# A change to a kernel

A Trainium2 kernel in raw Bass. Each change is traced through the code before it is run; then its result is given, and at the end why.

## The inputs

From the reference program:

~~~python
kernel_name = 'mk_gnn_resnorm_d1_gnn_r32_89f8e5'
_drawn_inputs = setup_inputs
def setup_inputs(seed: int=0):
    np.random.seed(seed)
    _w = jnp.asarray
    def _rec_inputs():
        import jax
        import jax.numpy as jnp
        _gk = jax.random.key(seed)
        x = -0.0002117 + 1 * jax.random.normal(jax.random.fold_in(_gk, 1), (10000, 512), jnp.float32)
        src = jax.random.randint(jax.random.fold_in(_gk, 2), (10000,), 0, 10000, jnp.int32)
        dst = jnp.minimum((10000 * jax.random.uniform(jax.random.fold_in(_gk, 3), (10000,)) ** 2.0).astype(jnp.int32), 9999)
        _o = jnp.argsort(dst, stable=True)
        src = src[_o]
        dst = dst[_o]
        return (x, src, dst)
    x, src, dst = _rec_inputs()
    def _L0_gnn_setup():
        import jax, jax.numpy as jnp
        import numpy as np
        from functools import partial
        N_NODES = 50000
        N_EDGES = 5000
        D = 512
        N_LAYERS = 8
        LN_EPS = 1e-05
        def _layer_norm(x, g, b):
            mu = jnp.mean(x, axis=-1, keepdims=True)
            var = jnp.mean(jnp.square(x - mu), axis=-1, keepdims=True)
            return (x - mu) * jax.lax.rsqrt(var + LN_EPS) * g + b
        key = jax.random.key(seed)
        ks = jax.random.split(key, 4)
        features = jax.random.normal(ks[0], (N_NODES, D), dtype=jnp.float32)
        src = jax.random.randint(ks[1], (N_EDGES,), 0, N_NODES, dtype=jnp.int64)
        dst = jax.random.randint(ks[2], (N_EDGES,), 0, N_NODES, dtype=jnp.int64)
        Ws = jax.random.normal(ks[3], (N_LAYERS, D, D), dtype=jnp.float32) * (1.0 / np.sqrt(D))
        bs = jnp.zeros((N_LAYERS, D), dtype=jnp.float32)
        ln_g = jnp.ones((N_LAYERS, D), dtype=jnp.float32)
        ln_b = jnp.zeros((N_LAYERS, D), dtype=jnp.float32)
        return {'features': features, 'src': src, 'dst': dst, 'Ws': Ws, 'bs': bs, 'ln_g': ln_g, 'ln_b': ln_b}
    _L0_gnn_all = _L0_gnn_setup()
    _L0_gnn_in = {k: v for k, v in _L0_gnn_all.items() if k in ('Ws', 'bs', 'ln_g', 'ln_b')}
    del _L0_gnn_all
    return {'x': x, 'src': src, 'dst': dst, 'L0_gnn_Ws': _L0_gnn_in['Ws'], 'L0_gnn_bs': _L0_gnn_in['bs'], 'L0_gnn_ln_g': _L0_gnn_in['ln_g'], 'L0_gnn_ln_b': _L0_gnn_in['ln_b']}
def setup_inputs(seed=0):
    import zlib
    import numpy as np
    out = dict(_drawn_inputs(seed))
    spreads = {'L0_gnn_bs': (0.0, 0.1), 'L0_gnn_ln_g': (1.0, 0.2), 'L0_gnn_ln_b': (0.0, 0.1)}
    factors = {}
    for name, (base, spread) in spreads.items():
        noise = np.random.default_rng([zlib.crc32(name.encode()), seed]).standard_normal(out[name].shape)
        drawn = base * np.exp(spread * noise) if base else spread * noise
        out[name] = jnp.asarray(drawn.astype(out[name].dtype))
    for name, factor in factors.items():
        out[name] = (out[name] * factor).astype(out[name].dtype)
    return out
~~~

## The kernel

This version passes the check below. Parts that the changes do not touch are left out, as marked.

~~~python
import concourse.bass as bass
from concourse import mybir
from contextlib import ExitStack
N = 10000
E = 10000
D = 512
LAYERS = 8
EPS = 1e-5
P = 128
KB = D // P
ET = P - 1
NE = 80
NR = 80
PADDED = NR * P
GS = 5
UN = 2 * GS
AHEAD = 3
FS = 8
COLS = 8
LEVELS = 3
SETS = LEVELS + 2
ITS_MIN, PAIRS_MIN = 3, 3
PRIME = 10
CT = 8
CE = CT * P
CH = NE // CT
HT = 16
G = 4
LOOKUPS = LEVELS + 3
FLY = 8
f32, f32r, i32, bf16 = mybir.dt.float32, mybir.dt.float32r, mybir.dt.int32, mybir.dt.bfloat16
ALU = mybir.AluOpType
ACT = mybir.ActivationFunctionType
def done(n):
    return n + PRIME
def straight(q):
    return q < CH or q % 3 == 2
def copied(q):
    return sum(not straight(i) for i in range(q))
def copy_no(a):
    return [q for q in range(LOOKUPS * CH) if not straight(q)][a]
def build(nc, x, src, dst, dst_prev, dst_row, Ws, bs, ln_g, ln_b, out):
    hbuf = nc.dram_tensor("h_rows", (PADDED, D), f32).ap()
    outs_d = nc.dram_tensor("out_degrees", (PADDED, COLS), f32).ap()
    ctx = ExitStack()
    with ctx:
        def sb(n, s, d=f32):
            return ctx.enter_context(nc.sbuf_tensor(n, s, d))
        def sem(n):
            return ctx.enter_context(nc.semaphore(n))
        agg_t = sb("agg_t", [P, KB, PADDED])
        w_hi = sb("w_hi", [P, KB, D], f32r)
        w_lo = sb("w_lo", [P, KB, D], f32r)
# ... lines 54 to 56 left out
        with nc.sbuf_tensor("rows", [P, UN, D], f32) as gathered:
            rows = gathered
        s_hi = sb("s_hi", [P, 2, KB, P], f32r)
        s_lo = sb("s_lo", [P, 2, KB, P], f32r)
        sb("rows_rest", [P, UN - 4, D])
        made = [rows[:, 4, :], rows[:, 5, :]]
        gam, bet = rows[:, 6, :], rows[:, 7, :]
        sel = sb("sel", [P, GS, P])
        iota = sb("iota", [P, P])
        ones_w = sb("ones_w", [P, P], f32r)
        negm = sb("negm", [2, 1])
        idx = sb("idx", [P, 2, NE + UN], i32)
        idx_now, idx_h = idx[:, 0, :], idx[:, 1, :]
        idx_f = sb("idx_f", [P, NR], i32)
        by_tile = sb("by_tile", [P, 2, NE + AHEAD])
        wgt, rel = by_tile[:, 0, :], by_tile[:, 1, :]
        q0 = sb("q0", [1, NE], i32)
        pairs_t = sb("pairs_t", [1, LAYERS], i32)
        its_t = sb("its_t", [1, LAYERS], i32)
        base_p = sb("base_p", [1, LAYERS], i32)
        base_i = sb("base_i", [1, LAYERS], i32)
        slot = sb("slot", [P, UN + 2], i32)
        quads_t = slot[0:1, UN:UN + 2]
        small = sb("small", [P, 25])
        stats = small[:, 0:12].rearrange("p (a b) -> p a b", b=6)
        mv = small[:, 12:16].rearrange("p (a b) -> p a b", b=2)
        var, rstd, mhalf, zcol = small[:, 16:18], small[:, 18:20], small[:, 20:21], small[:, 21:25]
        ps_g = ctx.enter_context(nc.psum_tensor("ps_a", [P, GS, KB, P], f32))
        ps_a = [ps_g[:, i, :, :] for i in range(GS)]
        ps_y = [ctx.enter_context(nc.psum_tensor(f"ps_y{i}", [P, D], f32)) for i in range(2)]
        ps_z = ctx.enter_context(nc.psum_tensor("ps_z", [P, D], f32))
        ps_l = [ps_g[:, 2 * i:2 * i + 2, :, :].rearrange("p a k n -> p (a k n)") for i in range(2)]
        ps_f = [ps_g[:, i, :, :].rearrange("p k n -> p (k n)") for i in range(GS)]
        ps_r = [ps_f[4], ps_y[0]]
        ps_t = [ps_z[:, :], ps_f[4]]
        class Space:
            at = 0
        def view(flat, shape, d):
            if d is not f32:
                flat = flat.bitcast(d)
            if len(shape) == 3:
                flat = flat.rearrange("p (a b) -> p a b", b=shape[2])
            if len(shape) == 4:
                flat = flat.rearrange("p (a b c) -> p a b c", b=shape[2], c=shape[3])
            if len(shape) == 5:
                flat = flat.rearrange("p (a b c d) -> p a b c d", b=shape[2], c=shape[3], d=shape[4])
            return flat
        def words(shape, d):
            size = 1
            for n in shape[1:]:
                size *= n
            return size * (2 if d is bf16 else 4) // 4
        def part(shape, d=f32):
            n = words(shape, d)
            flat = agg_t[:, :, :].rearrange("p k n -> p (k n)")[0:shape[0], Space.at:Space.at + n]
            Space.at += n
            return view(flat, shape, d)
        def lent(home, at, shape, d=f32):
            return view(home[0:shape[0], at:at + words(shape, d)], shape, d)
        w_raw_f = w_raw[:, :, :].rearrange("p a n -> p (a n)")
        rows_f = rows[:, :, :].rearrange("p a n -> p (a n)")
# ... lines 118 to 140 left out
        only = part([NR, P])
# ... lines 142 to 147 left out
        before = part([NR, SETS])
# ... lines 149 to 173 left out
        its_f, cnt_f = part([1, SETS]), part([1, SETS])
        limits = part([1, SETS, NE // UN])
        cnt_i = part([1, SETS], i32)
        lay_f = part([1, 4, LAYERS])
        src_hi, src_lo = part([P, NE // G, NR, G], bf16), part([P, NE // G, P, G], bf16)
        spot = Space.at
        dst_hi, dst_lo = part([P, NE // G, NR, G], bf16), part([P, NE // G, P, G], bf16)
        after, Space.at = Space.at, spot
# ... lines 182 to 186 left out
        after, Space.at = Space.at, spot
# ... lines 188 to 192 left out
        GX = 4
# ... lines 194 to 197 left out
        def final_rows(t, n):
            at = t // GX * D
            return agg_t[0:n, t % GX, at:at + D]
        hot_ok = sem("one_hots_made")
        hist_ok = sem("histograms_done")
# ... lines 203 to 219 left out
        outs_st = sem("out_degrees_stored")
        dg_in = [sem(f"out_degrees_in{k}") for k in range(FLY)]
        deg_ok = sem("degree_products_made")
        root_ok = sem("degree_roots_made")
        put_in = sem("edge_values_made")
        put_ok = sem("edge_values_placed")
        news_ok = sem("new_marks_placed")
        rel_ok = sem("edge_places_summed")
        v_step = sem("vector_steps")
        p_step = sem("pool_setup_steps")
        rows_clear = sem("zero_row_made")
        h_clear = sem("h_cleared")
        prev_in = sem("dst_prev_in")
        tick = sem("pool_ticks")
        setup_ok = sem("setup_done")
        g_in = [sem(f"rows_gathered{k}") for k in range(UN)]
        sel_ok = sem("selection_made")
        ix_ok = sem("gather_indices_ready")
        agg_ok = sem("tile_summed")
        ev_ok = sem("sums_kept")
        edge_ok = sem("first_column_added")
        raw_in = [sem(f"w_chunk_in{k}") for k in range(2)]
        b_in = sem("bias_in")
        gb_in = sem("gamma_beta_in")
        w_ok = sem("w_chunk_split")
        b_ok = sem("bias_split")
        hi_ok = sem("high_half_made")
        lo_ok = sem("low_half_made")
        y_ok = sem("product_done")
        st_ok = sem("stats_made")
        sturn_ok = sem("src_one_hots_turned")
        sturned = sem("turned_src_one_hots_kept")
        act_tick = sem("act_ticks")
        dve_tick = sem("dve_ticks")
        mv_ok = sem("mean_var_made")
        var_ok = sem("var_eps_made")
        rs_ok = sem("rstd_made")
# ... lines 257 to 259 left out
        h_st = [sem(f"h_stored{k}") for k in range(2)]
        pe_tick = sem("pe_ticks")
        sp_tick = sem("sp_ticks")
        wh_ok = sem("w_high_made")
        bh_ok = sem("bias_high_made")
        v_tail = sem("tail_cleared")
        zero_ok = sem("column_cleared")
        x_in = sem("x_rows_in")
        hf_in = [sem(f"h_tile_in{k}") for k in range(FS)]
        f_sum = sem("residual_added")
        f_st = sem("final_stats")
        f_mv = sem("final_mean_var")
        f_ve = sem("final_var_eps")
        f_rs = sem("final_rstd")
        f_sh = sem("final_shift")
        f_o = sem("final_rows_made")
        o_st = sem("out_stored")
        block = ctx.enter_context(nc.Block())
        def layer_counts(eng, L):
            own = slice(L, L + 1)
            pairs = eng.value_load(pairs_t[0:1, own], min_val=0, max_val=NR // 2 - PAIRS_MIN) + PAIRS_MIN
            its = eng.value_load(its_t[0:1, own], min_val=0, max_val=NE // UN - ITS_MIN) + ITS_MIN
            pb = eng.value_load(base_p[0:1, own], min_val=0, max_val=LAYERS * NR // 2)
            ib = eng.value_load(base_i[0:1, own], min_val=0, max_val=LAYERS * NE // UN)
            return pairs, its, pb, ib
        def all_tiles(eng):
            last = LAYERS - 1
            pairs = eng.value_load(pairs_t[0:1, last:last + 1], min_val=0, max_val=NR // 2 - PAIRS_MIN) + PAIRS_MIN
            pb = eng.value_load(base_p[0:1, last:last + 1], min_val=0, max_val=LAYERS * NR // 2)
            return pb * 2 + pairs * 2
        FULL = N // P
        TAIL = N - FULL * P
        QUADS = NR // GX
        TILES = [(t, P if t < FULL else TAIL) for t in range(FULL + 1)]
        @block.sync
        def _(sp):
            sp.dma_start(dst_i, dst).then_inc(h_st[1], 16)
# ... lines 297 to 306 left out
            counts = layer_counts(sp, 0)
            for L in range(LAYERS):
                pairs, its, pb, ib = counts
                base = pb * 2
                for q in range(KB):
# ... lines 312 to 316 left out
                sp.dma_start(b_raw[0:2, 0, :], bs[L, :].partition_broadcast(2)).then_inc(b_in, 16)
                sp.wait_ge(agg_ok, done(ib * UN + its * UN))
                sp.sem_inc(sp_tick, 1)
                sp.dma_start(gam, ln_g[L, :].partition_broadcast(P)).then_inc(gb_in, 16)
                sp.dma_start(bet, ln_b[L, :].partition_broadcast(P)).then_inc(gb_in, 16)
                if L + 1 < LAYERS:
                    counts = layer_counts(sp, L + 1)
                if L + 1 < LAYERS:
                    with sp.Fori(0, pairs) as pair:
                        c = pair * 2
                        for k in range(2):
                            j = base + c
                            sp.wait_ge(h_ok, done(j + k + 1))
                            sp.sem_inc(sp_tick, 1)
                            sp.dma_start(hbuf[bass.ds((c + k) * P, P), :], made[k])\
                              .then_inc(h_st[k], 16)
            spare = sp.value_load(quads_t[0:1, 0:1], min_val=0, max_val=QUADS - 2)
            late = sp.value_load(quads_t[0:1, 1:2], min_val=0, max_val=GX * (QUADS - 1) - 1)
            def load(q):
                sp.dma_start(agg_t[:, :, bass.ds(q * D, D)],
                             x[bass.ds(q * D, D), :].rearrange("(k p) n -> p k n", p=P)).then_inc(x_in, 16)
            sp.wait_ge(lo_ok, done(base + late + 1))
            sp.sem_inc(sp_tick, 1)
# ... lines 340 to 348 left out
            for k in range(FULL % GX):
                sp.dma_start(agg_t[:, k, at:at + D], x[at + k * P:at + k * P + P, :]).then_inc(x_in, 16)
            sp.dma_start(final_rows(FULL, TAIL), x[FULL * P:N, :]).then_inc(x_in, 16)
            for t, n in TILES:
# ... lines 353 to 356 left out
        def _(pool):
            g = nc.gpsimd
            for s in (rs_ok, var_ok, lo_ok):
                pool.sem_inc(s, PRIME)
            g.iota(ramp, pattern=[[1, P], [0, G]], base=0, channel_multiplier=0,
                   allow_small_or_imprecise_dtypes=True).then_inc(p_step, 1)
# ... lines 363 to 367 left out
            g.iota(iota_i, pattern=[[1, P]], base=0, channel_multiplier=0).then_inc(p_step, 1)
            pool.wait_ge(p_step, 6)
            g.affine_select(out=ident_f, in_=ident_f, compare_op=ALU.not_equal, fill=1.0, base=0,
                            pattern=[[-1, P]], channel_multiplier=1).then_inc(p_step, 1)
# ... lines 372 to 374 left out
            g.memset(negm[:, :], -1.0).then_inc(p_step, 1)
            pool.wait_ge(p_step, 10)
            g.affine_select(out=negm[:, :], in_=negm[:, :], compare_op=ALU.not_equal, fill=0.0, base=0,
                            pattern=[[0, 1]], channel_multiplier=1).then_inc(p_step, 1)
            g.tensor_copy(ident_b, ident_f).then_inc(p_step, 1)
            g.tensor_copy(before_b, before_p).then_inc(p_step, 1)
            g.tensor_copy(ones_b, ones).then_inc(p_step, 1)
            g.tensor_tensor(upto_b, before_p, ident_f, ALU.add).then_inc(p_step, 1)
            pool.wait_ge(h_st[0], 16)
            pool.wait_ge(outs_st, 16)
            for t in range(NE):
                if t >= FLY:
                    pool.wait_ge(dg_in[t % FLY], 16 * (t // FLY))
                pool.wait_ge(mk_ok, t // 2 + 1)
                g.indirect_dma_start(out=dtab[:, t, :], out_offset=None, in_=outs_d[:, :],
                                     in_offset=bass.IndirectOffsetOnAxis(ap=src_i[:, t:t + 1], axis=0))\
                 .then_inc(dg_in[t % FLY], 16)
            pool.wait_ge(setup_ok, 1)
            def sum_stage(L, table, its, ib):
                with pool.Fori(0, its) as group:
                    i = ib * UN + group * UN
                    for k in range(UN):
                        if k % GS == 0:
                            pool.wait_ge(ix_ok, ib * 2 + group * 2 + (L * 2 + k // GS + 1))
                            pool.sem_inc(tick, 1)
                        pool.wait_ge(agg_ok, done(i + k - UN + 1))
                        pool.sem_inc(tick, 1)
                        g.indirect_dma_start(out=rows[:, k, :], out_offset=None, in_=table[:, :],
                                             in_offset=bass.IndirectOffsetOnAxis(ap=slot[:, k:k + 1], axis=0))\
                         .then_inc(g_in[k], 16)
            def low(j, c, k):
                pool.wait_ge(hi_ok, done(j + 1))
                pool.sem_inc(tick, 1)
                g.tensor_tensor(s_lo[:, k, :, :], agg_t[:, :, bass.ds(c * P, P)], s_hi[:, k, :, :].bitcast(f32),
                                ALU.subtract).then_inc(lo_ok, 1)
            def inverse(j, k):
                pool.wait_ge(mv_ok, done(j + 1))
                pool.sem_inc(tick, 1)
                g.tensor_scalar(var[:, k:k + 1], mv[:, k, 1:2], EPS, None, ALU.add).then_inc(var_ok, 1)
                pool.wait_ge(var_ok, done(j + 1))
                g.tensor_tensor(rstd[:, k:k + 1], var[:, k:k + 1], mhalf[:, :], ALU.pow).then_inc(rs_ok, 1)
            def w_stage(pairs, pb):
                base, nb = pb * 2, pairs * 2
                low(base, 0, 0)
                low(base + 1, 1, 1)
                with pool.Fori(0, pairs - 1) as pair:
                    c = pair * 2
                    for k in range(2):
                        low(base + c + k + 2, c + k + 2, k)
                        inverse(base + c + k, k)
                inverse(base + nb - 2, 0)
                inverse(base + nb - 1, 1)
            def stored(n):
                for k in range(2):
                    pool.wait_ge(h_st[k], 16 + n * 8)
                    pool.sem_inc(tick, 1)
            counts = layer_counts(pool, 0)
            for L in range(LAYERS):
                pairs, its, pb, ib = counts
                if L > 0:
                    stored(pb * 2)
                sum_stage(L, hbuf if L > 0 else x, its, ib)
                if L + 1 < LAYERS:
                    counts = layer_counts(pool, L + 1)
                w_stage(pairs, pb)
            g.engine_nop().then_inc(lo_ok, 2)
            stored(all_tiles(pool))
            def gather(t, n):
                if t >= FS:
                    pool.wait_ge(f_sum, t - FS + 1)
                g.indirect_dma_start(out=rows[0:n, t % FS, :], out_offset=None, in_=hbuf[:, :],
                                     in_offset=bass.IndirectOffsetOnAxis(ap=idx_f[0:n, t:t + 1], axis=0))\
                 .then_inc(hf_in[t % FS], 16)
            for t, n in TILES[0:FS]:
                gather(t, n)
            for q in range(QUADS):
                for t, n in TILES[q * GX + FS:q * GX + FS + GX]:
                    gather(t, n)
                own = slice(q % 2 * GX, q % 2 * GX + len(TILES[q * GX:q * GX + GX]))
                pool.wait_ge(f_ve, q + 1)
                g.tensor_tensor(f_rstd[:, own], f_var[:, own], mhalf[:, :].to_broadcast([P, own.stop - own.start]),
                                ALU.pow).then_inc(f_rs, 1)
        @block.vector
        def _(dve):
            v = nc.vector
            for s in (w_ok, b_ok, mv_ok, t_ok, u_ok, edge_ok, st_ok):
                dve.sem_inc(s, PRIME)
            steps = [0]
            def link(ins):
                steps[0] += 1
                ins.then_inc(v_step, 1)
                dve.wait_ge(v_step, steps[0])
            v.memset(ones_w[:, :].bitcast(f32), 1.0).then_inc(v_step, 1)
            v.memset(b_rows[:, :].bitcast(f32), 0.0).then_inc(v_step, 1)
            v.memset(zcol[:, :], 0.0).then_inc(v_step, 1)
            v.memset(idx_now[:, NE:], 0.0).then_inc(v_step, 1)
            v.memset(idx_h[:, NE:], 0.0).then_inc(v_step, 1)
            v.memset(wgt[:, NE:], 0.0).then_inc(v_step, 1)
            v.memset(rel[:, NE:], 0.0).then_inc(v_step, 1)
# ... lines 474 to 482 left out
            def packed(values):
                return values.rearrange("p (a b) -> p a b", b=G)
            dve.wait_ge(p_step, 1)
            for n, high, low in ((2, dst_hi, dst_lo), (0, src_hi, src_lo)):
# ... lines 487 to 517 left out
            def mask(q):
                n, c = divmod(q, CH)
                low = dst_lo_t if n <= LEVELS else src_lo_t
                own = slice(c * CE, c * CE + CE)
                if straight(q):
                    dve.wait_ge(lk_ok, q + 1)
                    seen = ps_l[q % 2]
                else:
                    dve.wait_ge(lk_ev, copied(q) + 1)
                    seen = stage[:, copied(q) % 2, :]
# ... lines 528 to 544 left out
            def lookup(n):
                for q in range(n * CH, n * CH + CH):
                    mask(q)
                    if q > n * CH:
                        take(q - 1)
                take(n * CH + CH - 1)
# ... lines 551 to 573 left out
            link(v.tensor_tensor(scans, scans, cls, ALU.mult))
            link(v.tensor_reduce(fidx, scans.rearrange("p a b -> p b a"), mybir.AxisListType.X, ALU.add))
            v.engine_nop().then_inc(fid_ok, 1)
            link(v.tensor_copy(rank_i, fidx))
# ... lines 578 to 601 left out
            link(v.tensor_tensor(pos, pos, keep, ALU.mult))
            link(v.tensor_reduce(target, pos.rearrange("p a b -> p b a"), mybir.AxisListType.X, ALU.add))
            link(v.tensor_scalar(lost, sets_of, 0.5, float(P * P), ALU.is_lt, ALU.mult))
            link(v.tensor_tensor(target, target, lost, ALU.add))
# ... lines 606 to 615 left out
            for n in range(SETS):
                link(v.tensor_scalar(limits[:, n, :], iota[0:1, 0:NE // UN], float(UN * ET), ends[:, n:n + 1],
                                     ALU.mult, ALU.is_lt))
            link(v.tensor_reduce(its_f, limits, mybir.AxisListType.X, ALU.add))
            link(v.tensor_scalar(its_f, its_f, float(ITS_MIN), None, ALU.max))
            for n, (f, least, own, base) in enumerate(((cnt_f, PAIRS_MIN, pairs_t, base_p),
                                                       (its_f, ITS_MIN, its_t, base_i))):
                link(v.tensor_copy(lay_f[:, n, 0:LAYERS - SETS + 1],
                                   f[:, 0:1].to_broadcast([1, LAYERS - SETS + 1])))
                link(v.tensor_copy(lay_f[:, n, LAYERS - SETS + 1:LAYERS], f[:, 1:SETS]))
                link(v.tensor_tensor_scan(lay_f[:, 2 + n, :], ones_r[0:1, 0:LAYERS], lay_f[:, n, :], 0.0,
                                          ALU.mult, ALU.add))
                link(v.tensor_tensor(base[:, :], lay_f[:, 2 + n, :], lay_f[:, n, :], ALU.subtract))
                link(v.tensor_scalar(own[:, :], lay_f[:, n, :], float(-least), None, ALU.add))
            link(v.tensor_scalar(cnt_f[:, 0:1], lay_f[:, 0, LAYERS - 1:LAYERS], 1.0, None, ALU.add))
            link(v.tensor_copy(cnt_i[:, 0:1], cnt_f[:, 0:1]))
            link(v.tensor_scalar(cnt_i[:, 0:1], cnt_i[:, 0:1], 1, None, ALU.logical_shift_right))
# ... lines 633 to 676 left out
            v.tensor_copy(new_b, new_i).then_inc(news_ok, 1)
            link(v.tensor_copy(got_w.rearrange(flat), ps_f[1][:, 0:3 * NE]))
            link(v.tensor_scalar(got_i[:, 1, :], got_i[:, 1, :], 1, None, ALU.logical_shift_right))
            for index, n in ((idx_now, 0), (idx_h, 2)):
                link(v.scalar_tensor_tensor(index[:, 0:NE], got_i[:, n, :], float(P), got_i[:, n + 1, :],
                                            ALU.mult, ALU.add))
            link(v.tensor_tensor(got_w[:, 0, :], got_w[:, 0, :], got_w[:, 1, :], ALU.add))
            link(v.tensor_tensor(wgt[:, 0:NE], got_w[:, 0, :], got_w[:, 2, :], ALU.add))
            dve.wait_ge(rel_ok, 1)
            link(v.tensor_copy(rel[:, 0:NE], ps_f[2][:, 0:NE]))
            link(v.tensor_copy(sum_q, ps_f[3][0:1, 0:NE]))
            link(v.tensor_tensor_scan(scan_q, ones_r[0:1, 0:NE], sum_q, 0.0, ALU.mult, ALU.add))
            link(v.tensor_tensor(q0[:, :], scan_q, sum_q, ALU.subtract))
            dve.wait_ge(h_clear, 16)
            v.engine_nop().then_inc(setup_ok, 1)
            def select(i, k):
                v.tensor_scalar(sel[:, k % GS, :], iota[:, :], rel[:, bass.ds(i, 1)], wgt[:, bass.ds(i, 1)],
                                ALU.is_equal, ALU.mult).then_inc(sel_ok, 1)
            def indices(L, t, half):
                table = idx_h if L > 0 else idx_now
                v.tensor_copy(slot[:, half * GS:half * GS + GS], table[:, bass.ds(t, GS)]).then_inc(ix_ok, 1)
            def first_tiles(L):
                for half in range(2):
                    indices(L, half * GS, half)
                for k in range(AHEAD):
                    select(k, k)
            def zero_tail(nb):
                v.tensor_copy(agg_t[:, :, bass.ds((nb - 2) * P, 2 * P)],
                              zcol[:, :].unsqueeze(2).to_broadcast([P, KB, 2 * P])).then_inc(v_tail, 1)
            def sum_stage(L, its, pb, ib, nb):
                base = pb * 2
                dve.wait_ge(lo_ok, done(base))
                dve.sem_inc(dve_tick, 1)
                zero_tail(nb)
                v.memset(agg_t[:, :, 0:1], 0.0).then_inc(zero_ok, 1)
                def tiles(first, end):
                    with dve.Fori(first, end) as group:
                        t = group * UN
                        i = ib * UN + t
                        for k in range(UN):
                            r0 = dve.value_load(q0[0:1, bass.ds(t + k, 1)], min_val=0, max_val=N + 1)
                            dve.wait_ge(agg_ok, done(i + k + 1))
                            select(t + k + AHEAD, k + AHEAD)
                            dve.wait_ge(edge_ok, done(i + k))
                            dve.sem_inc(dve_tick, 1)
                            dve.wait_ge(ev_ok, done(i + k + 1))
                            col = agg_t[:, :, bass.ds(r0, 1)]
                            v.tensor_tensor(col, ps_a[k % GS][:, :, 0:1], col, ALU.add).then_inc(edge_ok, 1)
                            if k % GS == GS - 3:
                                dve.wait_ge(g_in[k + 2], (ib + group + 1) * 16)
                                indices(L, t + k // GS * GS + UN, k // GS)
                for q in range(KB):
                    if q % 2 == 0:
                        tiles(q // 2, q // 2 + 1)
                    if q == 0:
                        dve.wait_ge(y_ok, done(base))
                        dve.sem_inc(dve_tick, 1)
                    dve.wait_ge(raw_in[q % 2], (L * 2 + q // 2 + 1) * 16)
                    dve.sem_inc(dve_tick, 1)
                    v.tensor_copy(w_hi[:, q, :], w_raw[:, q % 2, :]).then_inc(wh_ok, 1)
                    dve.wait_ge(wh_ok, L * KB + q + 1)
                    v.tensor_tensor(w_lo[:, q, :], w_raw[:, q % 2, :], w_hi[:, q, :].bitcast(f32), ALU.subtract)\
                     .then_inc(w_ok, 1)
                dve.wait_ge(b_in, (L + 1) * 16)
                dve.sem_inc(dve_tick, 1)
                v.tensor_copy(b_rows[0:2, :], b_raw[0:2, 0, :]).then_inc(bh_ok, 1)
                dve.wait_ge(bh_ok, L + 1)
                v.scalar_tensor_tensor(b_rows[0:2, :], b_rows[0:2, :].bitcast(f32), negm[:, :], b_raw[0:2, 0, :],
                                       ALU.mult, ALU.add).then_inc(b_ok, 1)
                tiles(2, its)
                if L + 1 < LAYERS:
                    dve.wait_ge(ix_ok, ib * 2 + its * 2 + (L * 2 + 2))
                    dve.wait_ge(sel_ok, ib * UN + its * UN + (L + 1) * AHEAD)
                    dve.sem_inc(dve_tick, 1)
                    first_tiles(L + 1)
            def centre(j, k):
                dve.wait_ge(y_ok, done(j + 1))
                v.bn_stats(stats[:, k, :], ps_y[k][:, :]).then_inc(st_ok, 1)
                dve.wait_ge(st_ok, done(j + 1))
                dve.sem_inc(dve_tick, 1)
                v.bn_aggr(mv[:, k, :], stats[:, k, :]).then_inc(mv_ok, 1)
                dve.wait_ge(h_ok, done(j - 1))
                dve.wait_ge(mv_ok, done(j + 1))
                dve.sem_inc(dve_tick, 1)
                v.scalar_tensor_tensor(ps_t[k], ps_y[k][:, :], mv[:, k, 0:1], gam,
                                       ALU.subtract, ALU.mult).then_inc(t_ok, 1)
            def scale(j, k):
                dve.wait_ge(t_ok, done(j + 1))
                dve.sem_inc(dve_tick, 1)
                dve.wait_ge(rs_ok, done(j + 1))
                v.scalar_tensor_tensor(ps_t[k], ps_t[k], rstd[:, k:k + 1], bet,
                                       ALU.mult, ALU.add).then_inc(u_ok, 1)
            def w_stage(L, pairs, pb):
                base, nb = pb * 2, pairs * 2
                dve.wait_ge(gb_in, (L + 1) * 32)
                dve.sem_inc(dve_tick, 1)
                centre(base, 0)
                with dve.Fori(0, pairs - 1) as pair:
                    j = base + pair * 2
                    for k in range(2):
                        centre(j + k + 1, 1 - k)
                        scale(j + k, k)
                scale(base + nb - 2, 0)
                centre(base + nb - 1, 1)
                scale(base + nb - 1, 1)
            link(v.memset(agg_t[:, :, 1:4 * P], 0.0))
            first_tiles(0)
            counts = layer_counts(dve, 0)
            for L in range(LAYERS):
                pairs, its, pb, ib = counts
                sum_stage(L, its, pb, ib, pairs * 2)
                if L + 1 < LAYERS:
                    counts = layer_counts(dve, L + 1)
                w_stage(L, pairs, pb)
            def add(t, n):
                dve.wait_ge(hf_in[t % FS], 16 * (t // FS + 1))
                own = final_rows(t, n)
                v.tensor_tensor(own, own, rows[0:n, t % FS, :], ALU.add).then_inc(f_sum, 1)
            def spread(t, n):
                dve.wait_ge(f_sum, t + 1)
                v.bn_stats(f_stats[0:n, t % FS, :], final_rows(t, n)).then_inc(f_st, 1)
            def mean(t, n):
                dve.wait_ge(f_st, t + 1)
                v.bn_aggr(f_mean[0:n, t % FS, :], f_stats[0:n, t % FS, :]).then_inc(f_mv, 1)
            def shift(q):
                own = slice(q % 2 * GX, q % 2 * GX + len(TILES[q * GX:q * GX + GX]))
                dve.wait_ge(f_rs, q + 1)
                v.scalar_tensor_tensor(f_shift[:, own], f_mean[:, own, 0], -1.0, f_rstd[:, own],
                                       ALU.mult, ALU.mult).then_inc(f_sh, 1)
# ... lines 806 to 819 left out
        def _(act):
            a = nc.scalar
            for s in (ev_ok, hi_ok, h_ok):
                act.sem_inc(s, PRIME)
            for n in range(2 * CH):
                u, table = n // 2, (dst_hi_t, dst_lo_t)[n % 2]
                rows_n = (NR, P)[n % 2]
                act.wait_ge(turn_ok, n + 1)
                a.activation(table[:, u * CE:u * CE + CE], ps_l[n % 2][0:rows_n, :], ACT.Copy).then_inc(turned, 1)
            def copy(q):
                c = copied(q)
                act.wait_ge(lk_ok, q + 1)
                if c >= 2:
                    act.wait_ge(mk_ok, copy_no(c - 2) + 1)
                a.activation(stage[:, c % 2, :], ps_l[q % 2], ACT.Copy).then_inc(lk_ev, 1)
            def turn(m):
                table = (src_hi_t, src_lo_t)[m % 2]
                rows_n = (NR, P)[m % 2]
                act.wait_ge(sturn_ok, m + 1)
                a.activation(table[:, m // 2 * D:m // 2 * D + D], ps_z[0:rows_n, :], ACT.Copy).then_inc(sturned, 1)
            for q in range((LEVELS + 1) * CH):
                if not straight(q):
                    copy(q)
                turn(q)
            act.wait_ge(deg_ok, 1)
            a.activation(root_e, deg_e, ACT.Sqrt).then_inc(root_ok, 1)
            for q in range((LEVELS + 1) * CH, LOOKUPS * CH):
                if not straight(q):
                    copy(q)
            act.preload_act_table(ACT.Gelu)
            def hold(s, n):
                act.wait_ge(s, n)
                act.sem_inc(act_tick, 1)
            act.wait_ge(setup_ok, 1)
            def sum_stage(L, its, pb, ib):
                hold(lo_ok, done(pb * 2))
                act.wait_ge(v_tail, L + 1)
                act.wait_ge(zero_ok, L + 1)
                with act.Fori(0, its) as group:
                    t = group * UN
                    for k in range(UN):
                        i = ib * UN + t
                        r0 = act.value_load(q0[0:1, bass.ds(t + k, 1)], min_val=0, max_val=N + 1)
                        hold(agg_ok, done(i + k + 1))
                        hold(ev_ok, done(i + k))
                        a.activation(agg_t[:, :, bass.ds(r0 + 1, P - 1)], ps_a[k % GS][:, :, 1:P], ACT.Copy)\
                         .then_inc(ev_ok, 1)
            def high(j, c, k):
                hold(y_ok, done(j - 1))
                a.activation(s_hi[:, k, :, :], agg_t[:, :, bass.ds(c * P, P)], ACT.Copy).then_inc(hi_ok, 1)
            def gelu(j, j_pair, k, last, at):
                hold(u_ok, done(j + 1))
                hold(h_st[k], j_pair * 8 + 16)
                a.activation(made[k], ps_t[k], ACT.Gelu).then_inc(h_ok, 1)
                if last:
                    hold(h_ok, done(j + 1))
                    act.dma_start(hbuf[at, :], made[k]).then_inc(h_st[k], 16)
            def w_stage(L, pairs, its, pb, ib):
                base, nb = pb * 2, pairs * 2
                hold(edge_ok, done(ib * UN + its * UN))
                hold(ev_ok, done(ib * UN + its * UN))
                hold(b_ok, done(L + 1))
                for n in range(3):
                    high(base + n, n, n % 2)
                with act.Fori(0, pairs - 2) as pair:
                    c = pair * 2
                    for k in range(2):
                        j = base + c
                        high(j + k + 3, c + k + 3, 1 - k)
                        gelu(j + k, j, k, L + 1 == LAYERS, bass.ds((c + k) * P, P))
                high(base + nb - 1, nb - 1, 1)
                for n in range(4, 0, -1):
                    gelu(base + nb - n, base + nb - n - n % 2, n % 2, L + 1 == LAYERS,
                         bass.ds((nb - n) * P, P))
            counts = layer_counts(act, 0)
            for L in range(LAYERS):
                pairs, its, pb, ib = counts
                sum_stage(L, its, pb, ib)
                if L + 1 < LAYERS:
                    counts = layer_counts(act, L + 1)
                w_stage(L, pairs, its, pb, ib)
            def add_eps(q):
                last = min(q * GX + GX, len(TILES))
                own = slice(q % 2 * GX, q % 2 * GX + last - q * GX)
                act.wait_ge(f_mv, last)
                a.activation(f_var[:, own], f_mean[:, own, 1], ACT.Copy, bias=EPS).then_inc(f_ve, 1)
            def result(q):
                act.wait_ge(f_sh, q + 1)
                for t, n in TILES[q * GX:q * GX + GX]:
                    k, own = t % FS, final_rows(t, n)
                    a.activation(own, own, ACT.Identity, bias=f_shift[0:n, k:k + 1], scale=f_rstd[0:n, k:k + 1])\
                     .then_inc(f_o, 1)
# ... lines 912 to 917 left out
        def _(pe):
            mm = nc.tensor.matmul
            for s in (agg_ok, y_ok):
                pe.sem_inc(s, PRIME)
            def count(c, high, low, acc, ready):
                pe.wait_ge(hot_ok, ready + 2 * c + 2)
                for t in range(c * HT, c * HT + HT):
                    m = mm(acc[0:NR, 0:P], high[:, t // G, :, t % G], low[:, t // G, :, t % G], start=t == 0, stop=t == NE - 1)
                if c == NE // HT - 1:
                    m.then_inc(hist_ok, 1)
            def turn_dst(u):
                for k, (hot, rows_n) in enumerate(((dst_hi, NR), (dst_lo, P))):
                    if u > 0:
                        pe.wait_ge(turned, 2 * u + k - 1)
                    for j in range(CT):
                        m = mm(ps_l[k][0:rows_n, j * P:j * P + P], hot[:, (u * CT + j) // G, :, j % G], ident_b,
                               start=True, stop=True)
                    m.then_inc(turn_ok, 1)
            def turn_src(m_no):
                hot, rows_n = ((src_hi, NR), (src_lo, P))[m_no % 2]
                if m_no > 0:
                    pe.wait_ge(sturned, m_no)
                for j in range(KB):
                    m = mm(ps_z[0:rows_n, j * P:j * P + P], hot[:, m_no // 2, :, j], ident_b,
                           start=True, stop=True)
                m.then_inc(sturn_ok, 1)
# ... lines 944 to 950 left out
            def look_up(q):
                n, c = divmod(q, CH)
                values = flags_b if n <= LEVELS else rank_h[:, n - LEVELS - 1, :]
                high = dst_hi_t if n <= LEVELS else src_hi_t
                if q < 2:
                    pe.wait_ge(turned, 2 * CH)
                elif straight(q - 2):
                    pe.wait_ge(mk_ok, q - 1)
                else:
                    pe.wait_ge(lk_ev, copied(q - 2) + 1)
                if c == 0:
# ... lines 962 to 968 left out
            def sum_up(q):
                pe.wait_ge(mk_ok, q + 1)
                if q >= 2:
                    pe.wait_ge(fl_ev, q - 1)
                for j in range(CT):
                    m = mm(ps_r[q % 2][:, j:j + 1], masked[:, q % 2, j * P:j * P + P], ones_b[:, 0:1],
                           start=True, stop=True)
                m.then_inc(rd_ok, 1)
            def add_up(q):
                pe.wait_ge(sc_in, q + 1)
                for j in range(CT):
                    t = q % CH * CT + j
                    m = mm(ps_y[1][0:NR, 0:P], hot_c[:, q % 2, j // G, :, j % G], src_lo[:, t // G, :, t % G],
                           start=t == 0, stop=t == NE - 1)
                m.then_inc(sc_ok, 1)
# ... lines 984 to 999 left out
            def ranks():
                pe.wait_ge(sums_ok, 1)
                mm(ps_y[1][0:NR, 0:SETS], before_p[0:NR, 0:NR], row_sums, start=True, stop=False)
                mm(ps_y[1][0:NR, 0:SETS], ones[0:NR, 0:NR], row_past, start=False, stop=True).then_inc(pre_ok, 1)
                mm(ps_y[1][0:1, 8:8 + SETS], ones[0:NR, 0:1], row_sums, start=True, stop=True).then_inc(pre_ok, 1)
                pe.wait_ge(fid_ok, 1)
                nc.tensor.transpose(ps_y[1][:, P:P + NR], fidx, ident_f[0:NR, 0:NR]).then_inc(fidt_ok, 1)
            def places():
                pe.wait_ge(keep_ok, 1)
                marks = keep.rearrange("p a b -> p (a b)")
                mm(ps_y[1][:, 0:SETS * NE], before_b, marks, start=True, stop=True).then_inc(place_ok, 1)
                mm(ps_z[:, 0:SETS * NE], ones_b, marks, start=True, stop=True).then_inc(place_ok, 1)
# ... lines 1012 to 1030 left out
            pe.wait_ge(setup_ok, 1)
            def sum_stage(L, its, ib):
                with pe.Fori(0, its) as group:
                    for k in range(UN):
                        i = ib * UN + group * UN
                        pe.wait_ge(sel_ok, i + (L * AHEAD + k + 1))
                        pe.sem_inc(pe_tick, 1)
                        pe.wait_ge(g_in[k], (ib + group + 1) * 16)
                        pe.sem_inc(pe_tick, 1)
                        for b in range(KB):
                            m = mm(ps_a[k % GS][:, b, :], rows[:, k, b * P:(b + 1) * P], sel[:, k % GS, :],
                                   start=True, stop=True)
                        m.then_inc(agg_ok, 1)
            def w_stage(L, pairs, pb):
                base = pb * 2
# ... lines 1046 to 1073 left out
def kernel(x, src, dst, L0_gnn_Ws, L0_gnn_bs, L0_gnn_ln_g, L0_gnn_ln_b):
# ... lines 1075 to 1077 left out
    def tiles(e):
        flat = np.full(NE * ET, N, e.dtype)
        flat[:E] = e
        laid = np.full((P, NE), N, e.dtype)
        laid[:ET] = flat.reshape(NE, ET).T
        return laid
# ... lines 1084 to 1089 left out
    args = [nc.dram_tensor(k, v.shape, mybir.dt.from_np(v.dtype), kind="ExternalInput").ap()
            for k, v in arrays.items()]
    args.append(nc.dram_tensor("out_0", (N, D), f32, kind="ExternalOutput").ap())
# ... lines 1093 to 1095 left out
~~~

## The check

Each version is built for the chip and then run in the instruction-level simulator with its race detector on. The run must end, and the outputs must be finite and agree with the reference within bounds. A version can fail by a data race, a semaphore race, a deadlock, NaN or inf, wrong values, a read of memory that it has not written, or a refusal by the build. The simulator fills memory that was never written with NaN and refuses most reads of bytes that still belong to an earlier tile.

## Change 1, to the kernel above

~~~diff
--- before.py
+++ after.py
@@ -14,7 +14,7 @@
 PADDED = NR * P
 GS = 5
 UN = 2 * GS
-AHEAD = 3
+AHEAD = 4
 FS = 8
 COLS = 8
 LEVELS = 3
@@ -235,6 +235,7 @@
         g_in = [sem(f"rows_gathered{k}") for k in range(UN)]
         sel_ok = sem("selection_made")
         ix_ok = sem("gather_indices_ready")
+        dg_ok = sem("half_issued")
         agg_ok = sem("tile_summed")
         ev_ok = sem("sums_kept")
         edge_ok = sem("first_column_added")
@@ -275,6 +276,9 @@
         f_o = sem("final_rows_made")
         o_st = sem("out_stored")
         block = ctx.enter_context(nc.Block())
+        def first_columns(engine, t):
+            return nc.values_load_multi_w_load_instructions(q0[0:1, bass.ds(t, UN)], engines=(engine,),
+                                                            min_val=0, max_val=N + 1)[1]
         def layer_counts(eng, L):
             own = slice(L, L + 1)
             pairs = eng.value_load(pairs_t[0:1, own], min_val=0, max_val=NR // 2 - PAIRS_MIN) + PAIRS_MIN
@@ -390,6 +394,9 @@
                                      in_offset=bass.IndirectOffsetOnAxis(ap=src_i[:, t:t + 1], axis=0))\
                  .then_inc(dg_in[t % FLY], 16)
             pool.wait_ge(setup_ok, 1)
+            def indices(L, t, half):
+                table = idx_h if L > 0 else idx_now
+                g.tensor_copy(slot[:, half * GS:half * GS + GS], table[:, bass.ds(t, GS)]).then_inc(ix_ok, 1)
             def sum_stage(L, table, its, ib):
                 with pool.Fori(0, its) as group:
                     i = ib * UN + group * UN
@@ -399,9 +406,20 @@
                             pool.sem_inc(tick, 1)
                         pool.wait_ge(agg_ok, done(i + k - UN + 1))
                         pool.sem_inc(tick, 1)
+                        last = k % GS == GS - 1
                         g.indirect_dma_start(out=rows[:, k, :], out_offset=None, in_=table[:, :],
-                                             in_offset=bass.IndirectOffsetOnAxis(ap=slot[:, k:k + 1], axis=0))\
+                                             in_offset=bass.IndirectOffsetOnAxis(ap=slot[:, k:k + 1], axis=0),
+                                             engine_sem=dg_ok)\
                          .then_inc(g_in[k], 16)
+                        if last:
+                            pool.wait_ge(dg_ok, i + k + 1)
+                            pool.sem_inc(tick, 1)
+                            indices(L, group * UN + (k - GS + 1 + UN), k // GS)
+                if L + 1 < LAYERS:
+                    pool.wait_ge(ix_ok, ib * 2 + its * 2 + (L * 2 + 2))
+                    pool.sem_inc(tick, 1)
+                    for half in range(2):
+                        indices(L + 1, half * GS, half)
             def low(j, c, k):
                 pool.wait_ge(hi_ok, done(j + 1))
                 pool.sem_inc(tick, 1)
@@ -428,6 +446,8 @@
                 for k in range(2):
                     pool.wait_ge(h_st[k], 16 + n * 8)
                     pool.sem_inc(tick, 1)
+            for half in range(2):
+                indices(0, half * GS, half)
             counts = layer_counts(pool, 0)
             for L in range(LAYERS):
                 pairs, its, pb, ib = counts
@@ -692,12 +712,7 @@
             def select(i, k):
                 v.tensor_scalar(sel[:, k % GS, :], iota[:, :], rel[:, bass.ds(i, 1)], wgt[:, bass.ds(i, 1)],
                                 ALU.is_equal, ALU.mult).then_inc(sel_ok, 1)
-            def indices(L, t, half):
-                table = idx_h if L > 0 else idx_now
-                v.tensor_copy(slot[:, half * GS:half * GS + GS], table[:, bass.ds(t, GS)]).then_inc(ix_ok, 1)
-            def first_tiles(L):
-                for half in range(2):
-                    indices(L, half * GS, half)
+            def first_tiles():
                 for k in range(AHEAD):
                     select(k, k)
             def zero_tail(nb):
@@ -713,18 +728,14 @@
                     with dve.Fori(first, end) as group:
                         t = group * UN
                         i = ib * UN + t
+                        firsts = first_columns(mybir.EngineType.DVE, t)
                         for k in range(UN):
-                            r0 = dve.value_load(q0[0:1, bass.ds(t + k, 1)], min_val=0, max_val=N + 1)
-                            dve.wait_ge(agg_ok, done(i + k + 1))
-                            select(t + k + AHEAD, k + AHEAD)
                             dve.wait_ge(edge_ok, done(i + k))
                             dve.sem_inc(dve_tick, 1)
                             dve.wait_ge(ev_ok, done(i + k + 1))
-                            col = agg_t[:, :, bass.ds(r0, 1)]
+                            col = agg_t[:, :, bass.ds(firsts[k], 1)]
                             v.tensor_tensor(col, ps_a[k % GS][:, :, 0:1], col, ALU.add).then_inc(edge_ok, 1)
-                            if k % GS == GS - 3:
-                                dve.wait_ge(g_in[k + 2], (ib + group + 1) * 16)
-                                indices(L, t + k // GS * GS + UN, k // GS)
+                            select(t + k + AHEAD, k + AHEAD)
                 for q in range(KB):
                     if q % 2 == 0:
                         tiles(q // 2, q // 2 + 1)
@@ -745,10 +756,9 @@
                                        ALU.mult, ALU.add).then_inc(b_ok, 1)
                 tiles(2, its)
                 if L + 1 < LAYERS:
-                    dve.wait_ge(ix_ok, ib * 2 + its * 2 + (L * 2 + 2))
                     dve.wait_ge(sel_ok, ib * UN + its * UN + (L + 1) * AHEAD)
                     dve.sem_inc(dve_tick, 1)
-                    first_tiles(L + 1)
+                    first_tiles()
             def centre(j, k):
                 dve.wait_ge(y_ok, done(j + 1))
                 v.bn_stats(stats[:, k, :], ps_y[k][:, :]).then_inc(st_ok, 1)
@@ -780,7 +790,7 @@
                 centre(base + nb - 1, 1)
                 scale(base + nb - 1, 1)
             link(v.memset(agg_t[:, :, 1:4 * P], 0.0))
-            first_tiles(0)
+            first_tiles()
             counts = layer_counts(dve, 0)
             for L in range(LAYERS):
                 pairs, its, pb, ib = counts
@@ -857,12 +867,12 @@
                 act.wait_ge(zero_ok, L + 1)
                 with act.Fori(0, its) as group:
                     t = group * UN
+                    firsts = first_columns(mybir.EngineType.Activation, t)
                     for k in range(UN):
                         i = ib * UN + t
-                        r0 = act.value_load(q0[0:1, bass.ds(t + k, 1)], min_val=0, max_val=N + 1)
                         hold(agg_ok, done(i + k + 1))
                         hold(ev_ok, done(i + k))
-                        a.activation(agg_t[:, :, bass.ds(r0 + 1, P - 1)], ps_a[k % GS][:, :, 1:P], ACT.Copy)\
+                        a.activation(agg_t[:, :, bass.ds(firsts[k] + 1, P - 1)], ps_a[k % GS][:, :, 1:P], ACT.Copy)\
                          .then_inc(ev_ok, 1)
             def high(j, c, k):
                 hold(y_ok, done(j - 1))
~~~

### Trace

1. Hunks in order.
 - `AHEAD = 4` changes the width of `by_tile`, the first selections and PE's `sel_ok` constants.
 - A new semaphore `dg_ok` is added.
 - `first_columns` loads UN values of `q0` in one call.
 - Pool gains `indices`, writing `slot` and counting `ix_ok`.
 - Pool's `sum_stage` passes `engine_sem=dg_ok`, refills half of `slot` after each five gathers, and preloads both halves for the next layer.
 - Pool issues `indices(0, ...)` after `setup_ok`.
 - DVE loses `indices`, the waits on `agg_ok` and `g_in`, and the wait on `ix_ok`. Its `select` moves behind the column add.
 - ACT takes `r0` from `firsts[k]`.

2. Sizes. `by_tile` grows from 83 to 84 columns in each of two planes, 8 bytes per partition. `wgt[:, NE:]` and `rel[:, NE:]` are memset whole, so the new column is written. The last select is t+k+AHEAD = 70+9+4 = 83, the last column. In bounds.

3. Does the selection slot get overwritten while PE reads it? Body k writes `sel[:, (k+4)%5, :]`, the slot of tile k-1. DVE no longer waits on `agg_ok`, but it passes `dve.wait_ge(ev_ok, done(i + k + 1))` first. ACT increments that only after `hold(agg_ok, done(i + k + 1))`, and PE's matmuls complete in program order by the Trainium skill's TensorE page. Tile k-1 has therefore been read. At k=0 in a middle group, slot 4 belongs to the previous group's tile 9, which is covered too.

4. Can PE overwrite a bank that is still being read? Tile T writes `ps_a[T % GS]`, last read for tile T-5. PE's gate is `sel_ok`, and select T now sits in body T-4. That body has passed `edge_ok >= done(T-4)`, so the column add of T-5 is complete, and `ev_ok >= done(T-3)`, so ACT's copies through T-4 are complete. For T=5, body 1 waits for add 0 and copy 1; bank 0 is free. With five banks and four selections ahead the distance is exact, and the `edge_ok` wait closes it.

5. The removed `agg_ok` wait also guarded DVE's read of `ps_a[k % GS][:, :, 0:1]`. The `ev_ok` wait stands after PE's completion and after ACT's read of the same bank, so neither stale data nor a bank collision follows. PE works meanwhile in other banks, up to tile k+3; tile k+4 is selected after this add is issued and uses bank (k+4)%5, a different one.

6. Layer boundary. Layer L ends with ib·10 + its·10 + (L+1)·4 selections, exactly the count in `dve.wait_ge(sel_ok, ...)`. PE's first wait in the next layer is one more, so it takes a fresh selection, not a prefetched one. With its=8, the wasted selects for 80..83 occupy slots 0..3, and `first_tiles()` rewrites them after that wait. Tiles 0..3 of the next layer use banks 0..3, whose last adds are tiles 75..78; body 79 waited for add 78. Tile 4 uses bank 4, and its selection in the new body 0 waits for add 79.

7. Bank 4 is also `ps_t[1]`, read by `gelu` at the end of a layer. Could tile 4 of the next layer reach it early? Pool runs `stored(pb * 2)` before any new gather, and both `h_st` counts follow the stores, which follow `h_ok`. PE waits on `g_in` for each tile. All GELU reads are finished before then. The same chain protects `made`, `gam` and `bet` inside `rows`. The body of PE's `w_stage` is left out; its own gates are not in the diff.

8. Index counts. Two initial copies make `ix_ok` = 2. In layer 0, group 0 waits for 1 and 2. After gather 4 the copy for tiles 10..14 makes 3; after gather 9 the next makes 4. Group 1 waits for 3 and 4. At the end of layer L, ib·2 + its·2 + (L+1)·2 copies exist, and the wait `(L * 2 + 2)` matches. The preload adds two, and the next layer waits for ib'·2 + (L+1)·2 + 1, the first preloaded half. All increments now come from Pool, in its queue order, so no other engine can meet the wait.

9. Bounds and contents of `indices`. In group 7, k=9, t = 70+5+10 = 85 and the slice is 85..89; `idx` has NE+UN = 90 columns, with its tail memset by `idx_now[:, NE:]` and `idx_h[:, NE:]`. Int32 copies in SBUF are an operation that the Trainium skill lists for GpSimd. The tables are final before `setup_ok`, for which Pool waits. `slot` columns 0..9 do not touch `quads_t` in 10..11.

10. Is `slot` rewritten while a gather still needs its offsets? Formerly the last gather's data semaphore guarded this. Now all ten gathers name `engine_sem=dg_ok`, and Pool waits for i+k+1. With one increment per gather, group 0 waits for 5 and 10; layer 1 starts at i = its·10, so the count carries on. The offsets are consumed when the Q7 cores build descriptors: the Trainium skill's DMA page has GpSimd generate them in software for indirect DMAs. A signal of that engine part's end suffices for reuse of the offsets. The data still count on `g_in`. What `engine_sem` does inside the builder is not shown; its name and the count agree with this reading.

11. Pool after Pool through SBUF: the Q7 cores may run apart, so a gather must wait for the copy. `pool.wait_ge(ix_ok, ...)` stands before each half. The preload overwrites wasted prefetches only after its `ix_ok` wait; the last gathers were covered by the `dg_ok` wait for k=9.

12. Cycles? Gather 0..4 need the initial copies; the first refill needs only issued gathers. Gather 10 needs tile 0's sum, which needs selection 0 and gather 0. Body k on DVE waits for copy k, hence selection k, made in first_tiles (k<4) or body k-4. Pool no longer waits for DVE's refills. No cycle closes.

13. `firsts`: slice t..t+9 ends at 79 for group 7, within `q0`. Values are the same ones loaded earlier per tile, with the same bounds 0..N+1, and `q0` is static after setup. Ten live registers per engine replace a few; the limit and the helper's return order are not printed, so some build risk remains. ACT's slice `firsts[k] + 1` has the same extent as before.

14. `dg_ok` reaches at most 640, in the range of `agg_ok`, and one semaphore is added to the list in the printed part.

15. Weighing: no step gives a fault. The riskiest access is the refill of `slot` straight behind the gathers, closed by `pool.wait_ge(dg_ok, i + k + 1)`; next is the reuse of a bank at distance five, closed by `edge_ok >= done(i + k)`. The forecast is a pass, with the leftover doubt on `engine_sem` and the multi-value load.

Verdict before the run: it passes the check (chance of passing: 79 in 100).

### Result

The version failed with a data race.

~~~text
RaceCondition: Single-core race (core 0)
WRITE(slot) without proper synchronization with prior op READ(slot) that updates rows_gathered0 to 16, but this WRITE only waited on rows_gathered0 >= 0.
Prior Instruction I-1550 :  PL DMACopy out=[dt.float32@rows_set:[[5120, 128], [1, 512]]] in=[dt.float32@in_x_set:[[512, 10000], [1, 512]], dt.int32@slot_set:[[12, 128], [1, 1]], R[Pool_last_index_1548]] queue=qPoolDynamic mode=Copy oob_is_err=True cce_op=AluOpType.bypass single_packet=False ant_dge_precooked=False  update:S[rows_gathered0]+=16 update:S[half_issued]++1
Current Instruction I-1581 :  PL TensorCopy out=[dt.int32@slot_set:[[12, 128], [1, 5]]] in=[dt.int32@idx_set:R[Pool_tmp_1586][[180, 128], [1, 5]]]  update:S[gather_indices_ready]++1
~~~

## Trying a fix

The message sets the copy I-1581, which writes five columns of `slot`, against gather I-1550, which reads its offsets from `slot` and raises `rows_gathered0` to 16. The copy has waited on that semaphore only for 0. Its one wait after the five gathers is `pool.wait_ge(dg_ok, i + k + 1)`, 5 at the first refill. The gather does raise `half_issued` by 1, yet the detector does not take that as the end of its read: step 10 trusted the wrong signal. The change dropped DVE's `g_in` and `agg_ok` waits before the refill. A repair must wait for `g_in` of all five gathers of the half, at (ib + group + 1) * 16 each. Placed before `indices` on Pool, this also covers the preload of `slot` for layer L + 1.

~~~diff
--- before.py
+++ after.py
@@ -414,4 +414,7 @@
                         if last:
                             pool.wait_ge(dg_ok, i + k + 1)
+                            for n in range(k - GS + 1, k + 1):
+                                pool.sem_inc(tick, 1)
+                                pool.wait_ge(g_in[n], (ib + group + 1) * 16)
                             pool.sem_inc(tick, 1)
                             indices(L, group * UN + (k - GS + 1 + UN), k // GS)
~~~

Each copy now follows the completion of every gather that read its half, and later increments of those `g_in` semaphores come from gathers that Pool issues after the wait. No cycle arises: a gather already issued needs nothing more from Pool. `tick` gains ten per group, 640 at most, below counts that `h_st` already reaches. The remaining doubt is a second fault hidden behind the first, in the four selections ahead or `first_columns`. Chance of passing: 83 in 100.

The patched version passed the check.

The run confirms that waiting for the data of all five gathers orders the refill and the preload; no chip ran it. This cures the fault and keeps both copies on Pool, but gives up refilling while that half's gathers are in flight, holds Pool's next gathers back until that half's data have landed, and makes the `dg_ok` wait redundant. "A repair must wait for `g_in` of all five gathers" is false: the first kernel passed with `dve.wait_ge(g_in[k + 2], (ib + group + 1) * 16)` and an `agg_ok` wait covering three.

## Why change 1 failed

The deciding rule comes from the message and the passing run: a gather's read of its offsets is held open until the writer knows of its data semaphore, or of one whose increments come after that read; an increment of `engine_sem` does not close it. Before the change, DVE's `g_in[k + 2]` wait and its `agg_ok` wait, reached through PE's `g_in` waits, protected the refill.

Harm to a chip is unclear: nothing printed shows what `engine_sem` marks.

The trace in hindsight. Step 10 went wrong: "A signal of that engine part's end suffices for reuse of the offsets." It assumed that `engine_sem=dg_ok` releases the offset read, while admitting that the builder's meaning was not shown. The same step recalled the data semaphore as the old guard and let it go.

In the first kernel no wait of its own covers the fourth gather of each half. The wait for the fifth gather's data likely covers that gather's read of its offsets.

Step 11 repeats the error for the preload: "the last gathers were covered by the `dg_ok` wait". Step 15 named the right access but closed it with the same line. Step 13's build doubt is settled: the patched version keeps `firsts`.

To carry over. When the buffer of an indirect DMA's offsets is refilled behind a new issue-level semaphore in place of the DMA's data semaphore, check that the writer still knows of the data semaphore, or of a later DMA's that covers the read: this checker holds the offset read open until then.
